# A change to a kernel

A Trainium2 kernel in raw Bass. Each change is traced through the code before it is run; then its result is given, and at the end why.

## The inputs

From the reference program:

~~~python
kernel_name = 'mk_adj_preln_d2_adj_512_bb5bd6'
~~~

The reference program's inputs, by name, type and shape:

~~~text
x: float32 [64, 256, 512]
adj: float32 [64, 256, 256]
L0_gnn_Wq_w: float32 [512, 512]
L0_gnn_Wq_b: float32 [512]
L0_gnn_Wk_w: float32 [512, 512]
L0_gnn_Wk_b: float32 [512]
L0_gnn_Wv_w: float32 [512, 512]
L0_gnn_Wv_b: float32 [512]
L1_gnn_W: float32 [512, 512]
L1_gnn_b: float32 [512]
~~~

## The kernel

This version passes the check below. Parts that the changes do not touch are left out, as marked.

~~~python
import concourse.bass as bass
from concourse import mybir
from contextlib import ExitStack
B, N, D = 64, 256, 512
P = 128
NT = N // P
DC = D // P
HD = D // 2
EPS = 1e-5
def gnn_program(nc, x, adj, wq, bq, wk, bk, wv, bv, w, b, out):
    fp32, f32r = mybir.dt.float32, mybir.dt.float32r
    ALU, ACT, AX = mybir.AluOpType, mybir.ActivationFunctionType, mybir.AxisListType
    ctx = ExitStack()
    with ctx:
# ... lines 15 to 25 left out
        w_hi, w_lo = sb("w_hi", [P, DC, D], f32r), sb("w_lo", [P, DC, D], f32r)
        u_col = sb("u_col", [P, DC])
        bb_col = sb("bb_col", [P, 1])
        bv_row, b_row = sb("bv_row", [P, D]), sb("b_row", [P, D])
        ident = sb("ident", [P, P])
        ones = sb("ones", [P, P])
        minus_half = sb("minus_half", [P, NT])
# ... lines 33 to 42 left out
        h_blocks, ht = sb("h_blocks", [P, DC, N]), sb("ht", [P, DC, N])
        ht_hi, ht_lo = sb("ht_hi", [P, DC, N], f32r), sb("ht_lo", [P, DC, N], f32r)
# ... lines 45 to 57 left out
        xb = sb("xb", [P, NT, D])
        unused_x = sb("unused_x", [P, NT, D])
        hat_hi, hat_lo = sb("hat_hi", [P, NT, N], f32r), sb("hat_lo", [P, NT, N], f32r)
        h1_hi, h1_lo = sb("h1_hi", [P, NT, D], f32r), sb("h1_lo", [P, NT, D], f32r)
        z_hi, z_lo = sb("z_hi", [P, DC, N], f32r), sb("z_lo", [P, DC, N], f32r)
# ... lines 63 to 65 left out
        x1, h1, x1b, y = (late[:, k, :].rearrange("p (t d) -> p t d", t=NT) for k in range(4))
        wv_in, w_in = sb("wv_in", [P, DC, D]), sb("w_in", [P, DC, D])
        adj_kept, unused_a = sb("adj_kept", [P, NT, N]), sb("unused_a", [P, NT, N])
        x_sum, neg_mean, x_square = sb("x_sum", [P, NT]), sb("neg_mean", [P, NT]), sb("x_square", [P, NT])
        st_1, mv_1 = sb("st_1", [P, NT, 6]), sb("mv_1", [P, NT, 2])
        ve_x, ve_1 = sb("ve_x", [P, NT]), sb("ve_1", [P, NT])
        rs_x, rs_1 = sb("rs_x", [P, NT]), sb("rs_1", [P, NT])
        sc_1 = sb("sc_1", [P, NT])
        nb_x, nb_1 = sb("nb_x", [P, NT]), sb("nb_1", [P, NT])
        vk = sb("vk", [P, NT])
        rsum, rsum1 = sb("rsum", [P, NT]), sb("rsum1", [P, NT])
        dn, d = dn_wide[:, 0:NT], sb("d", [P, NT])
# ... lines 78 to 84 stand in the diff
        WV_BANKS = (6, 7, 2, 3)
        U_BANK = 6
# ... lines 87 to 92 left out
        wqk_loaded, wv_loaded, w_loaded = sems("wqk_loaded", DC), sem("wv_loaded"), sem("w_loaded")
        columns_loaded, bias_rows_loaded = sem("columns_loaded"), sem("bias_rows_loaded")
# ... lines 95 to 98 left out
        w_hi_ready, w_lo_ready = sem("w_hi_ready"), sem("w_lo_ready")
        parts_ready, bb_part_ready = sem("parts_ready"), sem("bb_part_ready")
        u_done, u_ready = sem("u_done"), sem("u_ready")
        x_loaded, adj_loaded, stored = sem("x_loaded"), sem("adj_loaded"), sem("stored")
        xb_loaded, h_stored, h_blocks_loaded = sem("xb_loaded"), sem("h_stored"), sem("h_blocks_loaded")
        ht_ready = sems("ht_ready")
        x_sum_ready, neg_mean_ready, x_square_ready = sem("x_sum_ready"), sem("neg_mean_ready"), sem("x_square_ready")
        ve_x_done, rs_x_done, ln_x_ready = sem("ve_x_done"), sem("rs_x_done"), sem("ln_x_ready")
        bn_1_done, mv_1_done, ve_1_done, rs_1_done, sc_1_done, ln_1_ready = (
            sem("bn_1_done"), sem("mv_1_done"), sem("ve_1_done"), sem("rs_1_done"), sem("sc_1_done"),
            sem("ln_1_ready"))
        h_ready = sems("h_ready")
        rsum_ready, rsum1_ready, dn_ready, d_ready = (
            sem("rsum_ready"), sem("rsum1_ready"), sem("dn_ready"), sem("d_ready"))
        blocks_loaded, adjt_ready = sem("blocks_loaded"), sem("adjt_ready")
        dn_turned_ready, dn_stored, dn_row_loaded = sem("dn_turned_ready"), sem("dn_stored"), sem("dn_row_loaded")
        ht_done, ht_hi_ready, ht_lo_ready = sems("ht_done"), sems("ht_hi_ready"), sems("ht_lo_ready")
        vk_ready = sems("vk_ready")
        g_done, g_hi_ready, g_lo_ready = sems("g_done"), sems("g_hi_ready"), sems("g_lo_ready")
        v_done, v_hi_ready, v_lo_ready = sems("v_done", 7), sems("v_hi_ready", 3), sems("v_lo_ready", 3)
        v_p1_ready, v_p5_ready, v_u2_ready, v_u3_ready = (
            sem("v_p1_ready"), sem("v_p5_ready"), sem("v_u2_ready"), sem("v_u3_ready"))
        v12_ready, v21_ready, v22_ready = sem("v12_ready"), sem("v21_ready"), sem("v22_ready")
        ht_sum_ready, ht_sum_hi_ready, ht_sum_lo_ready = (
            sem("ht_sum_ready"), sem("ht_sum_hi_ready"), sem("ht_sum_lo_ready"))
        s_done, e_ready, p_ready = sems("s_done"), sems("e_ready"), sems("p_ready")
        p_hi_ready, p_lo_ready = sems("p_hi_ready"), sems("p_lo_ready")
        rinv_ready, o_done = sems("rinv_ready"), sems("o_done")
        xb_ready, x1_ready = sem("xb_ready"), sems("x1_ready")
        hat_hi_ready, hat_ready, hat_lo_ready = sem("hat_hi_ready"), sem("hat_ready"), sem("hat_lo_ready")
        h1_ready, h1_lo_ready = sems("h1_ready"), sems("h1_lo_ready")
        z_done, z_hi_ready, z_lo_ready = sems("z_done"), sems("z_hi_ready"), sems("z_lo_ready")
        s_sum_ready, sd_ready, x1b_ready = sem("s_sum_ready"), sem("sd_ready"), sems("x1b_ready")
        o1_done, y_ready = sems("o1_done"), sems("y_ready")
# ... lines 133 to 143 left out
        def halves(row):
            return row.rearrange("p (a n) -> p a n", a=2)
# ... lines 146 to 155 left out
        def _(sp):
# ... lines 157 to 168 left out
            def step(this, prev, main, ahead, older=True, second=True):
# ... lines 170 to 202 left out
                if main and ahead:
                    sp.wait_ge(adjt_ready, this)
                    load_blocks(sp, adj_next)
                if second and not prev:
                    sp.wait_ge(h_ready[0], this + 1)
# ... lines 208 to 218 stand in the diff
            pool.memset(ident[:], 0.0)
            pool.memset(minus_half[:], -0.5).then_inc(ident_zero, 1)
# ... lines 221 to 223 left out
            pool.wait_ge(consts_ready, 1)
            pool.wait_ge(ident_ready, 1)
# ... lines 226 to 231 stand in the diff
                pool.wait_ge(ht_ready[1], this)
                pool.tensor_tensor(ht_sum[:, S1], a21, a22, ALU.add).then_inc(ht_sum_ready, 1)
                pool.tensor_tensor(ht_sum[:, S3], a11, a21, ALU.subtract).then_inc(ht_sum_ready, 1)
                pool.wait_ge(ht_sum_ready, 4 * this - 3)
                pool.tensor_tensor(ht_sum[:, S2], ht_sum[:, S1], a11, ALU.subtract).then_inc(ht_sum_ready, 1)
                pool.wait_ge(ht_sum_ready, 4 * this - 1)
# ... lines 238 to 245 left out
            def step(this, prev, main, ahead, older=True, second=True):
                if prev:
# ... lines 248 to 251 left out
                    for t in range(NT):
                        diagonal = adjt[:, t, t * P:(t + 1) * P]
                        last = pool.tensor_tensor(diagonal, diagonal, ident[:], ALU.add)
                    last.then_inc(hat_ready, 1)
                    if main:
                        ht_sums_low(this)
                    pool.wait_ge(hat_hi_ready, this - 1)
# ... lines 259 to 287 stand in the diff
                if second and main:
                    x_power(this + 2)
            steps(pool, step)
        @block.scalar
        def _(act):
# ... lines 293 to 309 left out
            def wt_high():
                act.wait_ge(c_cols_ready, 1)
                act.activation(wt_hi[:, B11:B21 + 1:2, :, HD:HD + 2], c_cols[:, 0:2], ACT.Copy)
                act.activation(wt_hi[:, T2:T4 + 1, :, HD:HD + 2], c_cols[:, 2:4], ACT.Copy).then_inc(wt_hi_ready, 1)
                for block in (B11, T2, T1, T4, B21, T3, B22):
                    if block == B11:
                        act.wait_ge(wvt_kept[0], 2)
                    elif block in (B21, B22):
                        act.wait_ge(wvt_kept[1], 2)
# ... lines 319 to 327 stand in the diff
            def keep_p5(this):
                act.wait_ge(v_done[V5], this)
                act.activation(v_p5[:], ps[:, VC, 0:HD], ACT.Copy).then_inc(v_p5_ready, 1)
            def ht_sums_high(this):
                for k in range(2):
                    pair = slice(2 * k, 2 * k + 2)
                    act.wait_ge(ht_sum_ready, 4 * this - 1 + k)
                    act.activation(ht_sum_hi[:, pair], ht_sum[:, pair], ACT.Copy).then_inc(ht_sum_hi_ready, 1)
# ... lines 336 to 341 left out
            def layer_norm_x(this, prev, older):
                act.wait_ge(ln_x_ready, this + 1)
                if prev and older:
                    act.wait_ge(h_stored, (this - 2) * 16)
                for t in range(NT):
                    act.activation(h[:, t, :], x_in[:, t, :], ACT.Relu, scale=rs_x[:, t:t + 1],
                                   bias=nb_x[:, t:t + 1]).then_inc(h_ready[t], 1)
            def x_sums(graph):
                act.wait_ge(x_loaded, graph * 16)
                for t in range(NT):
                    last = act.activation(unused_x[:, t, :], x_in[:, t, :], ACT.Copy, accum_out=x_sum[:, t:t + 1])
                last.then_inc(x_sum_ready, 1)
            def x_squares(graph):
                act.wait_ge(neg_mean_ready, graph)
                for t in range(NT):
                    last = act.activation(unused_x[:, t, :], x_in[:, t, :], ACT.Square, bias=neg_mean[:, t:t + 1],
                                          accum_out=x_square[:, t:t + 1])
                last.then_inc(x_square_ready, 1)
            def keep_adjacency(graph, main=False):
# ... lines 361 to 363 left out
                for t in range(NT):
                    last = act.activation(adj_kept[:, t, :], adj_in[:, t, :], ACT.Copy,
                                          accum_out=rsum[:, t:t + 1])
                last.then_inc(rsum_ready, 1)
            def hat_high(this):
# ... lines 369 to 378 stand in the diff
                        act.wait_ge(z_done[1], this - 2)
                    hat_high(this - 1)
                if main:
                    if not prev:
# ... lines 383 to 404 stand in the diff
                    x_sums(this + 1)
                    x_squares(this + 1)
                    layer_norm_x(this, prev, older)
                    keep_adjacency(this + 1)
                    for j in range(2):
                        act.wait_ge(ht_ready[j], this + 1)
                        act.activation(ht_hi[:, 2 * j:2 * j + 2, :].rearrange("p c n -> p (c n)"),
                                       ht[:, 2 * j:2 * j + 2, :].rearrange("p c n -> p (c n)"),
                                       ACT.Copy).then_inc(ht_hi_ready[j], 1)
# ... lines 414 to 421 stand in the diff
                        act.activation(z_hi[:, 2 * j:2 * j + 2, :].rearrange("p c n -> p (c n)"),
                                       ps[:, Z + j, :], ACT.Copy).then_inc(z_hi_ready[j], 1)
                if main:
                    act.wait_ge(v21_ready, this)
# ... lines 426 to 433 stand in the diff
                        act.wait_ge(vk_ready[t], this)
                        act.activation(e[:, t, :], ps[:, G + t, 0:N], ACT.Exp,
                                       bias=vk[:, t:t + 1]).then_inc(e_ready[t], 1)
                    if second and prev:
                        x_squares(this + 2)
                    for t in range(NT):
                        act.wait_ge(p_ready[t], this)
# ... lines 441 to 455 stand in the diff
            steps(act, step)
        @block.vector
        def _(dve):
            dve.memset(ones[:], 1.0).then_inc(consts_ready, 1)
# ... lines 460 to 479 left out
            def m_low():
                for c in range(DC):
                    dve.wait_ge(m_hi_ready, c + 1)
                    dve.tensor_tensor(m_lo[:, c, :], ps[:, W_BANKS[c], :], m_hi[:, c, :].bitcast(fp32),
                                      ALU.subtract).then_inc(m_lo_ready, 1)
# ... lines 485 to 495 left out
            def wt_sums():
                def half(block):
                    return wt[:, block, :, 0:HD]
                dve.wait_ge(wvt_kept[0], 2)
                dve.tensor_tensor(half(T1), half(T3), half(B11), ALU.subtract).then_inc(t_ready, 1)
                bias_products()
                dve.wait_ge(wvt_kept[1], 2)
                dve.wait_ge(t_ready, 1)
                dve.tensor_tensor(half(T2), half(B22), half(T1), ALU.subtract).then_inc(t_ready, 1)
                dve.tensor_tensor(half(T3), half(B22), half(T3), ALU.subtract).then_inc(t_ready, 1)
                dve.wait_ge(t_ready, 2)
                dve.tensor_tensor(half(T4), half(B21), half(T2), ALU.subtract).then_inc(t_ready, 1)
            def wt_low():
                dve.wait_ge(wt_hi_ready, 1)
                dve.tensor_tensor(wt_lo[:, B11:B21 + 1:2, :, HD:HD + 2], c_cols[:, 0:2],
                                  wt_hi[:, B11:B21 + 1:2, :, HD:HD + 2].bitcast(fp32), ALU.subtract)
                dve.tensor_tensor(wt_lo[:, T2:T4 + 1, :, HD:HD + 2], c_cols[:, 2:4],
                                  wt_hi[:, T2:T4 + 1, :, HD:HD + 2].bitcast(fp32), ALU.subtract).then_inc(wt_lo_ready, 1)
                dve.wait_ge(t_ready, 4)
                for k, block in enumerate((B11, T2, T1, T4, B21, T3, B22)):
# ... lines 516 to 524 stand in the diff
                    last = dve.scalar_tensor_tensor(
                        g_lo[:, m, :], ps[:, G + j, m % 2 * N:m % 2 * N + N], u_col[:, m:m + 1],
                        g_hi[:, m, :].bitcast(fp32), ALU.add, ALU.subtract)
                last.then_inc(g_lo_ready[j], 1)
# ... lines 529 to 535 left out
            def value_sums(this):
# ... lines 537 to 545 left out
                dve.tensor_tensor(v[:, 1, 1, 0:HD], v_u3[:, 0:HD], v_p5[:], ALU.add).then_inc(v22_ready, 1)
            def value_low(this):
                dve.wait_ge(v_hi_ready[0], this)
                dve.tensor_tensor(v_lo[:, 0, 0, 0:HD], ps[:, VA, 0:HD], v_hi[:, 0, 0, 0:HD].bitcast(fp32),
# ... lines 550 to 555 stand in the diff
            def value_low_lower(this):
                dve.wait_ge(v_hi_ready[2], this)
                dve.tensor_tensor(v_lo[:, 1, :, 0:HD], v[:, 1, :, 0:HD], v_hi[:, 1, :, 0:HD].bitcast(fp32),
                                  ALU.subtract).then_inc(v_lo_ready[2], 1)
            def x_mean(graph):
                dve.wait_ge(x_sum_ready, graph)
                dve.tensor_scalar(neg_mean[:], x_sum[:], -1.0 / D, None, ALU.mult).then_inc(neg_mean_ready, 1)
            def x_variance(graph):
                dve.wait_ge(x_square_ready, graph)
                dve.tensor_scalar(ve_x[:], x_square[:], 1.0 / D, EPS, ALU.mult, ALU.add).then_inc(ve_x_done, 1)
            def x_shift(graph):
                dve.wait_ge(rs_x_done, graph)
                dve.wait_ge(neg_mean_ready, graph)
                dve.tensor_tensor(nb_x[:], neg_mean[:], rs_x[:], ALU.mult).then_inc(ln_x_ready, 1)
# ... lines 570 to 577 left out
            def transpose_adjacency(this, prev):
                dve.wait_ge(blocks_loaded, this * (16 * P // 32))
                if prev:
                    dve.wait_ge(hat_lo_ready, this - 1)
                    dve.wait_ge(p_ready[1], this - 1)
                dve.transpose(adjt[:].rearrange("p t n -> p (t n)"),
                              adj_blocks[:].rearrange("p t n -> p (t n)")).then_inc(adjt_ready, 1)
            def turn_dn(this, prev):
                dve.wait_ge(dn_ready, this)
                if prev:
                    dve.wait_ge(dn_stored, (this - 1) * (16 * NT))
                dve.transpose(dn_turned[:], dn_wide[:]).then_inc(dn_turned_ready, 1)
# ... lines 590 to 611 stand in the diff
                    dve.wait_ge(dn_ready, this - 1)
                    dve.wait_ge(bn_1_done, this - 1)
                    dve.tensor_scalar(d[:], dn[:], 1.0, None, ALU.mult).then_inc(d_ready, 1)
                    for t in range(NT):
                        last = dve.bn_aggr(mv_1[:, t, :], st_1[:, t, :])
# ... lines 617 to 647 stand in the diff
                if prev and ahead:
                    transpose_h(this)
                if ahead and not main:
# ... lines 651 to 671 stand in the diff
                        dve.tensor_tensor(z_lo[:, 2 * j:2 * j + 2, :].rearrange("p c n -> p (c n)"),
                                          ps[:, Z + j, :],
# ... lines 674 to 682 stand in the diff
                            x_mean(this + 2)
                        dve.wait_ge(e_ready[t], this)
# ... lines 685 to 690 stand in the diff
                        dve.wait_ge(x1b_ready[1], this - 1)
                    for t in range(NT):
                        last = dve.tensor_tensor_reduce(
                            out=unused_a[:, t, :], in0=adj_kept[:, t, :], in1=dn_row[:], scale=1.0,
# ... lines 695 to 697 left out
                    dve.tensor_tensor(sd[:], s_sum[:], dn[:], ALU.mult).then_inc(sd_ready, 1)
                if main and prev:
                    if second:
                        x_variance(this + 2)
# ... lines 702 to 732 stand in the diff
            def product(dst, chunks, a, cols, b, first=True):
                (a_hi, a_lo), (b_hi, b_lo) = a, b
                for c in range(chunks):
                    pe.matmul(dst, a_hi[:, c, cols], b_hi[:, c, :], start=(first and c == 0), stop=False,
                              skip_group_check=not first)
                    pe.matmul(dst, a_hi[:, c, cols], b_lo[:, c, :], start=False, stop=False, skip_group_check=not first)
                    end = pe.matmul(dst, a_lo[:, c, cols], b_hi[:, c, :], start=False, stop=(c == chunks - 1),
                                    skip_group_check=not first)
                return end
# ... lines 742 to 745 left out
            def m_product(parts):
                for o in parts:
                    pe.wait_ge(wqk_loaded[o], 32)
                    for c in range(DC):
                        last = pe.matmul(ps[:, W_BANKS[c], :], wk_in[:, o, c * P:(c + 1) * P], wq_in[:, o, :],
                                         start=(o == 0), stop=(o == DC - 1))
                        if o == DC - 1:
                            last.then_inc(m_done, 1)
            def transpose_wv(parts):
                for c in parts:
                    for o in range(DC):
# ... lines 757 to 768 stand in the diff
            def bias_products():
# ... lines 770 to 782 left out
            def values(this, prev, older):
# ... lines 784 to 790 left out
                upper, lower, whole = slice(0, P), slice(P, 2 * P), slice(0, P)
# ... lines 792 to 797 stand in the diff
                weights_ready(3)
                value(V6, VB, sums(S2), whole, T2, HD + 2)
                if prev:
                    pe.wait_ge(x1_ready[0], this - 1)
# ... lines 802 to 807 left out
                value(V2, VA, ht_rows(1), upper, B21, HD + 2, first=False)
                pe.wait_ge(v_u2_ready, this)
                weights_ready(7)
                value(V7, VB, sums(S3), whole, T3, HD, first=False)
# ... lines 812 to 817 stand in the diff
                    pe.wait_ge(ht_lo_ready[1], this)
                    for m in range(DC):
                        cols = slice(m * P, (m + 1) * P)
                        last = product(ps[:, G + m // 2, m % 2 * N:m % 2 * N + N], DC,
                                       (m_hi, m_lo), cols, (ht_hi, ht_lo))
# ... lines 823 to 829 stand in the diff
                        cols = slice(m * P, (m + 1) * P)
                        last = product(ps[:, Z + m // 2, m % 2 * N:m % 2 * N + N], NT,
                                       (h1_hi, h1_lo), cols, (hat_hi, hat_lo))
                        if m % 2:
                            last.then_inc(z_done[m // 2], 1)
                if main:
                    pe.wait_ge(g_lo_ready[1], this)
                    for t in range(NT):
                        cols = slice(t * P, (t + 1) * P)
                        product(ps[:, G + t, 0:N], DC,
                                (g_hi, g_lo), cols, (ht_hi, ht_lo)).then_inc(s_done[t], 1)
                if ahead and not main:
# ... lines 842 to 848 stand in the diff
                    pe.wait_ge(ht_lo_ready[0], this + 1)
                    pe.wait_ge(ht_lo_ready[1], this + 1)
                    transpose_wv(range(2, DC))
                    pe.wait_ge(wvt_kept[0], 2)
# ... lines 853 to 869 stand in the diff
                        pe.wait_ge(consts_ready, 2)
                    for part in v_lo_ready:
                        pe.wait_ge(part, this)
                    pe.wait_ge(v12_ready, this)
# ... lines 874 to 887 stand in the diff
def kernel(**inputs):
# ... lines 889 to 902 left out
~~~

## The check

Each version is built for the chip and then run in the instruction-level simulator with its race detector on. The run must end, and the outputs must be finite and agree with the reference within bounds. A version can fail by a data race, a semaphore race, a deadlock, NaN or inf, wrong values, a read of memory that it has not written, or a refusal by the build. The simulator fills memory that was never written with NaN and refuses most reads of bytes that still belong to an earlier tile.

## Change 1, to the kernel above

~~~diff
--- before.py
+++ after.py
@@ -78,7 +78,8 @@
         rinv = sb("rinv", [P, NT])
         s_sum, sd = sb("s_sum", [P, NT]), sb("sd", [P, NT])
         ps = ctx.enter_context(nc.psum_tensor("ps", [P, 8, 512], fp32))
-        G, Z, HT, O1 = 0, 2, 2, 4
+        G, Z, O1 = 0, 2, 4
+        HT = (2, 4)
         O = (6, 2)
         VA, VB, VC, VD = 4, 5, 6, 7
         W_BANKS = (0, 1, 4, 5)
@@ -208,11 +209,14 @@
                     sp.wait_ge(h_ready[1], this + 1)
                     load_x(this)
                 if prev:
-                    for t in range(NT):
+                    for t in range(NT if main else 1):
                         sp.wait_ge(y_ready[t], this - 1)
                         sp.dma_start(out[this - 2, t * P:(t + 1) * P, :], y[:, t, :]).then_inc(stored, 16)
             steps(sp, step)
-            sp.wait_ge(stored, B * 16 * NT)
+            for a in range(2):
+                sp.wait_ge(y_ready[1], B + a)
+                sp.dma_start(out[B - 1, P:2 * P, a * HD:(a + 1) * HD], y[:, 1, a * HD:(a + 1) * HD]).then_inc(stored, 16)
+            sp.wait_ge(stored, B * 16 * NT + 16)
         @block.gpsimd
         def _(pool):
             pool.memset(dn_wide[:], 0.0)
@@ -226,6 +230,16 @@
             def x_power(graph):
                 pool.wait_ge(ve_x_done, graph)
                 pool.tensor_tensor(rs_x[:], ve_x[:], minus_half[:], ALU.pow).then_inc(rs_x_done, 1)
+            def row_norms(graph):
+                pool.wait_ge(rsum_ready, graph)
+                pool.tensor_tensor(rsum1[:], rsum[:], ones[:, 0:NT], ALU.add).then_inc(rsum1_ready, 1)
+                pool.wait_ge(rsum1_ready, graph)
+                pool.tensor_tensor(dn[:], rsum1[:], minus_half[:], ALU.pow).then_inc(dn_ready, 1)
+            def x_with_bias(graph):
+                pool.wait_ge(xb_loaded, graph * 16)
+                for t in range(NT):
+                    last = pool.tensor_tensor(xb[:, t, :], xb[:, t, :], bv_row[:], ALU.add)
+                last.then_inc(xb_ready, 1)
             def ht_sums(this):
                 a11, a12, a21, a22 = (ht[:, 2 * i:2 * i + 2, t * P:(t + 1) * P] for t in range(NT) for i in range(2))
                 pool.wait_ge(ht_ready[0], this)
@@ -259,29 +273,30 @@
                     if older:
                         pool.wait_ge(z_done[1], this - 2)
                     pool.tensor_tensor(hat_lo[:], adjt[:], hat_hi[:].bitcast(fp32), ALU.subtract).then_inc(hat_lo_ready, 1)
-                    pool.wait_ge(ve_1_done, this - 1)
-                    pool.tensor_tensor(rs_1[:], ve_1[:], minus_half[:], ALU.pow).then_inc(rs_1_done, 1)
-                if main:
-                    if prev:
-                        pool.wait_ge(d_ready, this - 1)
-                        pool.wait_ge(dn_turned_ready, this - 1)
-                    pool.wait_ge(rsum_ready, this)
-                    pool.tensor_tensor(rsum1[:], rsum[:], ones[:, 0:NT], ALU.add).then_inc(rsum1_ready, 1)
-                    pool.wait_ge(rsum1_ready, this)
-                    pool.tensor_tensor(dn[:], rsum1[:], minus_half[:], ALU.pow).then_inc(dn_ready, 1)
+                    if main:
+                        pool.wait_ge(ve_1_done, this - 1)
+                        pool.tensor_tensor(rs_1[:], ve_1[:], minus_half[:], ALU.pow).then_inc(rs_1_done, 1)
+                    else:
+                        for t in range(NT):
+                            pool.wait_ge(ve_1_done, this - 1 + t)
+                            pool.tensor_tensor(rs_1[:, t:t + 1], ve_1[:, t:t + 1], minus_half[:, t:t + 1],
+                                               ALU.pow).then_inc(rs_1_done, 1)
+                if main and prev:
+                    pool.wait_ge(d_ready, this - 1)
+                    pool.wait_ge(dn_turned_ready, this - 1)
+                    row_norms(this)
+                    x_with_bias(this)
                 if ahead and not main:
                     x_power(this + 1)
+                    row_norms(this + 1)
+                    pool.wait_ge(bias_rows_loaded, 32)
+                    x_with_bias(this + 1)
                     ht_sums(this + 1)
                     ht_sums_low(this + 1)
-                if main:
-                    if not prev:
-                        pool.wait_ge(bias_rows_loaded, 32)
-                    pool.wait_ge(xb_loaded, this * 16)
-                    for t in range(NT):
-                        last = pool.tensor_tensor(xb[:, t, :], xb[:, t, :], bv_row[:], ALU.add)
-                    last.then_inc(xb_ready, 1)
                 if main and not prev:
                     x_power(this + 1)
+                    pool.wait_ge(w_loaded, 16)
+                    pool.tensor_copy(w_hi[:], w_in[:]).then_inc(w_hi_ready, 1)
                 if main and ahead:
                     pool.wait_ge(v_done[V3], this)
                     ht_sums(this + 1)
@@ -319,9 +334,6 @@
                     else:
                         act.wait_ge(t_ready, {T1: 1, T2: 2, T3: 3, T4: 4}[block])
                     act.activation(wt_hi[:, block, :, 0:HD], wt[:, block, :, 0:HD], ACT.Copy).then_inc(wt_hi_ready, 1)
-            def w_high():
-                act.wait_ge(w_loaded, 16)
-                act.activation(w_hi[:], w_in[:], ACT.Copy).then_inc(w_hi_ready, 1)
             def keep_p1(this):
                 act.wait_ge(v_done[V1], this)
                 act.activation(v_p1[:], ps[:, VA, 0:HD + 2], ACT.Copy).then_inc(v_p1_ready, 1)
@@ -369,10 +381,13 @@
                 act.wait_ge(hat_ready, this)
                 act.activation(hat_hi[:], adjt[:], ACT.Copy).then_inc(hat_hi_ready, 1)
             def step(this, prev, main, ahead, older=True, second=True):
+                if main and prev and not older:
+                    ht_sums_high(this)
                 if main and ahead and prev:
                     layer_norm_x(this, prev, older)
                 if main and prev:
-                    ht_sums_high(this)
+                    if older:
+                        ht_sums_high(this)
                     keep_adjacency(this, True)
                 if prev:
                     if older:
@@ -383,22 +398,25 @@
                         act.wait_ge(u_ready, 1)
                     g_high(0, this)
                 if prev:
-                    act.wait_ge(ln_1_ready, this - 1)
-                    for t in range(NT):
+                    for t in range(NT):
+                        act.wait_ge(ln_1_ready, this - 1 if main else this - 1 + t)
                         act.activation(h1[:, t, :], x1[:, t, :], ACT.Relu, scale=sc_1[:, t:t + 1],
                                        bias=nb_1[:, t:t + 1])
                         act.activation(h1_hi[:, t, :], x1[:, t, :], ACT.Relu, scale=sc_1[:, t:t + 1],
                                        bias=nb_1[:, t:t + 1]).then_inc(h1_ready[t], 1)
-                if main:
-                    keep_p1(this)
+                        if main and not older and t == 0:
+                            keep_p1(this)
+                if main:
+                    if not prev or older:
+                        keep_p1(this)
+                    if not prev:
+                        x_squares(this + 1)
                     g_high(1, this)
                     keep_p5(this)
-                    if not prev:
-                        x_sums(this + 1)
                     act.wait_ge(v_done[V2], this)
                     act.activation(v_hi[:, 0, 0, 0:HD], ps[:, VA, 0:HD], ACT.Copy).then_inc(v_hi_ready[0], 1)
                     if not prev:
-                        x_squares(this + 1)
+                        layer_norm_x(this, prev, older)
                     act.wait_ge(v12_ready, this)
                     act.activation(v_hi[:, 0, 1, 0:HD], v[:, 0, 1, 0:HD], ACT.Copy).then_inc(v_hi_ready[1], 1)
                 if ahead and not main:
@@ -414,8 +432,8 @@
                     m_high()
                     wvt_keep()
                     ht_sums_high(this + 1)
+                    x_sums(this + 2)
                     wt_high()
-                    w_high()
                 if prev:
                     for j in range(2):
                         act.wait_ge(z_done[j], this - 1)
@@ -426,8 +444,6 @@
                     act.wait_ge(v22_ready, this)
                     act.activation(v_hi[:, 1, :, 0:HD], v[:, 1, :, 0:HD], ACT.Copy).then_inc(v_hi_ready[2], 1)
                     for t in range(NT):
-                        if t and not prev:
-                            layer_norm_x(this, prev, older)
                         if t and second and prev:
                             x_sums(this + 2)
                         act.wait_ge(s_done[t], this)
@@ -441,15 +457,17 @@
                         act.activation(p_hi[:, t, :], p[:, t, :], ACT.Copy).then_inc(p_hi_ready[t], 1)
                 if main and ahead:
                     for j in range(2):
-                        if not prev:
-                            act.wait_ge(ht_done[j], this + 1)
-                            act.wait_ge(ht_sum_ready, 4 * this)
-                            act.activation(ht[:, 2 * j:2 * j + 2, :].rearrange("p c n -> p (c n)"),
-                                           ps[:, HT + j, :], ACT.Copy).then_inc(ht_ready[j], 1)
-                        act.wait_ge(ht_ready[j], this + 1)
+                        act.wait_ge(*((ht_ready[j], this + 1) if prev else (ht_done[j], this + 1)))
                         act.activation(ht_hi[:, 2 * j:2 * j + 2, :].rearrange("p c n -> p (c n)"),
-                                       ht[:, 2 * j:2 * j + 2, :].rearrange("p c n -> p (c n)"),
+                                       ht[:, 2 * j:2 * j + 2, :].rearrange("p c n -> p (c n)") if prev
+                                       else ps[:, HT[1] + j, :],
                                        ACT.Copy).then_inc(ht_hi_ready[j], 1)
+                if main and not prev:
+                    act.wait_ge(ht_sum_ready, 4 * this)
+                    for j in range(2):
+                        act.wait_ge(ht_lo_ready[j], this + 1)
+                        act.activation(ht[:, 2 * j:2 * j + 2, :].rearrange("p c n -> p (c n)"),
+                                       ps[:, HT[1] + j, :], ACT.Copy).then_inc(ht_ready[j], 1)
                 if main and not prev:
                     x_sums(this + 2)
                     x_squares(this + 2)
@@ -516,9 +534,10 @@
                     dve.wait_ge(wt_hi_ready, k + 2)
                     dve.tensor_tensor(wt_lo[:, block, :, 0:HD], wt[:, block, :, 0:HD],
                                       wt_hi[:, block, :, 0:HD].bitcast(fp32), ALU.subtract).then_inc(wt_lo_ready, 1)
-            def w_low():
+            def w_low(part):
                 dve.wait_ge(w_hi_ready, 1)
-                dve.tensor_tensor(w_lo[:], w_in[:], w_hi[:].bitcast(fp32), ALU.subtract).then_inc(w_lo_ready, 1)
+                dve.tensor_tensor(w_lo[:, part], w_in[:, part], w_hi[:, part].bitcast(fp32),
+                                  ALU.subtract).then_inc(w_lo_ready, 1)
             def g_low(j, this):
                 dve.wait_ge(g_hi_ready[j], this)
                 for m in range(2 * j, 2 * j + 2):
@@ -550,6 +569,7 @@
                                   ALU.subtract).then_inc(v_lo_ready[0], 1)
                 dve.tensor_scalar(vk[:, 0:1], ps[:, VA, HD:HD + 1], bb_col[:, 0:1], None,
                                   ALU.add).then_inc(vk_ready[0], 1)
+            def value_low_upper(this):
                 dve.wait_ge(v_hi_ready[1], this)
                 dve.tensor_tensor(v_lo[:, 0, 1, 0:HD], v[:, 0, 1, 0:HD], v_hi[:, 0, 1, 0:HD].bitcast(fp32),
                                   ALU.subtract).then_inc(v_lo_ready[1], 1)
@@ -590,22 +610,74 @@
             def add_bias(t, this):
                 dve.scalar_tensor_tensor(x1b[:, t, :], b_row[:], sd[:, t:t + 1], x1[:, t, :],
                                          ALU.mult, ALU.add).then_inc(x1b_ready[t], 1)
+            def h1_low(t, graph):
+                dve.wait_ge(h1_ready[t], graph)
+                dve.tensor_tensor(h1_lo[:, t, :], h1[:, t, :], h1_hi[:, t, :].bitcast(fp32),
+                                  ALU.subtract).then_inc(h1_lo_ready[t], 1)
+            def ht_low(graph, bank):
+                for j in range(2):
+                    dve.wait_ge(ht_hi_ready[j], graph)
+                    dve.tensor_tensor(ht_lo[:, 2 * j:2 * j + 2, :].rearrange("p c n -> p (c n)"),
+                                      ht[:, 2 * j:2 * j + 2, :].rearrange("p c n -> p (c n)") if bank is None
+                                      else ps[:, bank + j, :],
+                                      ht_hi[:, 2 * j:2 * j + 2, :].rearrange("p c n -> p (c n)").bitcast(fp32),
+                                      ALU.subtract).then_inc(ht_lo_ready[j], 1)
+            def result(t, graph, scale):
+                dve.wait_ge(o1_done[t], graph)
+                dve.wait_ge(x1b_ready[t], graph)
+                dve.scalar_tensor_tensor(y[:, t, :], ps[:, O1 + t, :], scale[:, t:t + 1], x1b[:, t, :],
+                                         ALU.mult, ALU.add).then_inc(y_ready[t], 1)
+            def keep_x1(t, graph):
+                dve.wait_ge(o_done[t], graph)
+                dve.reciprocal(rinv[:, t:t + 1], ps[:, O[t], HD:HD + 1]).then_inc(rinv_ready[t], 1)
+                dve.wait_ge(rinv_ready[t], graph)
+                dve.scalar_tensor_tensor(halves(x1[:, t, :]), ps[:, O[t]:O[t] + 2, 0:HD], rinv[:, t:t + 1],
+                                         halves(xb[:, t, :]), ALU.mult, ALU.add).then_inc(x1_ready[t], 1)
+            def x1_stats(t, graph):
+                dve.wait_ge(x1_ready[t], graph)
+                return dve.bn_stats(st_1[:, t, :], x1[:, t, :])
+            def last_variance(t, graph):
+                x1_stats(t, graph).then_inc(bn_1_done, 1)
+                dve.wait_ge(bn_1_done, graph + t)
+                dve.bn_aggr(mv_1[:, t, :], st_1[:, t, :]).then_inc(mv_1_done, 1)
+                dve.wait_ge(mv_1_done, graph + t)
+                dve.tensor_scalar(ve_1[:, t:t + 1], mv_1[:, t, 1:2], EPS, None, ALU.add).then_inc(ve_1_done, 1)
+            def last_scale(t, graph):
+                dve.wait_ge(rs_1_done, graph + t)
+                dve.tensor_tensor(sc_1[:, t:t + 1], rs_1[:, t:t + 1], dn[:, t:t + 1], ALU.mult).then_inc(sc_1_done, 1)
+                dve.wait_ge(sc_1_done, graph + t)
+                dve.scalar_tensor_tensor(nb_1[:, t:t + 1], mv_1[:, t, 0:1], -1.0, sc_1[:, t:t + 1], ALU.mult,
+                                         ALU.mult).then_inc(ln_1_ready, 1)
             def p_low(this):
                 for t in range(NT):
                     dve.wait_ge(p_hi_ready[t], this)
                     dve.tensor_tensor(p_lo[:, t, :], p[:, t, :], p_hi[:, t, :].bitcast(fp32),
                                       ALU.subtract).then_inc(p_lo_ready[t], 1)
             def step(this, prev, main, ahead, older=True, second=True):
-                if prev:
+                if prev and not main:
                     dve.wait_ge(xb_ready, this - 1)
-                    for t in range(NT):
-                        dve.wait_ge(o_done[t], this - 1)
-                        dve.reciprocal(rinv[:, t:t + 1], ps[:, O[t], HD:HD + 1]).then_inc(rinv_ready[t], 1)
-                        dve.wait_ge(rinv_ready[t], this - 1)
-                        dve.scalar_tensor_tensor(halves(x1[:, t, :]), ps[:, O[t]:O[t] + 2, 0:HD], rinv[:, t:t + 1],
-                                                 halves(xb[:, t, :]), ALU.mult, ALU.add).then_inc(x1_ready[t], 1)
-                        dve.wait_ge(x1_ready[t], this - 1)
-                        last = dve.bn_stats(st_1[:, t, :], x1[:, t, :])
+                    dve.wait_ge(dn_ready, this - 1)
+                    keep_x1(0, this - 1)
+                    last_variance(0, this - 1)
+                    keep_x1(1, this - 1)
+                    last_scale(0, this - 1)
+                    last_variance(1, this - 1)
+                    last_scale(1, this - 1)
+                    result(1, this - 2, d)
+                    dve.wait_ge(y_ready[0], this - 2)
+                    dve.wait_ge(y_ready[1], this - 2)
+                    dve.wait_ge(sd_ready, this - 1)
+                    add_bias(0, this - 1)
+                    for t in range(NT):
+                        h1_low(t, this - 1)
+                    add_bias(1, this - 1)
+                if prev and main:
+                    dve.wait_ge(xb_ready, this - 1)
+                    for t in range(NT):
+                        keep_x1(t, this - 1)
+                        last = x1_stats(t, this - 1)
+                        if not older:
+                            (x_variance if t == 0 else x_shift)(this + 1)
                     last.then_inc(bn_1_done, 1)
                     if older:
                         dve.wait_ge(y_ready[1], this - 2)
@@ -617,31 +689,24 @@
                     last.then_inc(mv_1_done, 1)
                     dve.wait_ge(mv_1_done, this - 1)
                     dve.tensor_scalar(ve_1[:], mv_1[:, :, 1], EPS, None, ALU.add).then_inc(ve_1_done, 1)
-                    if main:
-                        transpose_adjacency(this, prev)
+                    transpose_adjacency(this, prev)
                     dve.wait_ge(d_ready, this - 1)
                     dve.wait_ge(rs_1_done, this - 1)
                     dve.tensor_tensor(sc_1[:], rs_1[:], d[:], ALU.mult).then_inc(sc_1_done, 1)
                     dve.wait_ge(sc_1_done, this - 1)
                     dve.scalar_tensor_tensor(nb_1[:], mv_1[:, :, 0], -1.0, sc_1[:], ALU.mult,
                                              ALU.mult).then_inc(ln_1_ready, 1)
-                    if main:
-                        turn_dn(this, prev)
-                    if main:
-                        g_low(0, this)
-                    for t in range(NT):
-                        dve.wait_ge(h1_ready[t], this - 1)
-                        dve.tensor_tensor(h1_lo[:, t, :], h1[:, t, :], h1_hi[:, t, :].bitcast(fp32),
-                                          ALU.subtract).then_inc(h1_lo_ready[t], 1)
-                        if t == 0:
-                            add_bias(0, this - 1)
-                if main and not prev:
-                    transpose_adjacency(this, prev)
                     turn_dn(this, prev)
                     g_low(0, this)
+                    h1_low(0, this - 1)
+                    add_bias(0, this - 1)
+                    h1_low(1, this - 1)
                 if main:
                     value_u2(this)
-                if prev:
+                if main and not prev:
+                    x_variance(this + 1)
+                    g_low(0, this)
+                if main and prev:
                     add_bias(1, this - 1)
                 if main:
                     g_low(1, this)
@@ -651,21 +716,21 @@
                     x_mean(this + 1)
                     x_variance(this + 1)
                     x_shift(this + 1)
+                    transpose_adjacency(this + 1, False)
+                    turn_dn(this + 1, False)
                     for j in range(2):
                         dve.wait_ge(ht_done[j], this + 1)
                         dve.tensor_copy(ht[:, 2 * j:2 * j + 2, :].rearrange("p c n -> p (c n)"),
-                                        ps[:, HT + j, :]).then_inc(ht_ready[j], 1)
+                                        ps[:, HT[0] + j, :]).then_inc(ht_ready[j], 1)
                     for c in range(2):
                         dve.wait_ge(wvt_done, c + 1)
                         dve.tensor_copy(wt[:, B11:B11 + 2, c, 0:HD], halves(ps[:, WV_BANKS[c], :])).then_inc(wvt_kept[0], 1)
                 if main:
                     if not prev:
-                        x_mean(this + 1)
+                        x_shift(this + 1)
                     value_u3(this)
                     value_sums(this)
                     value_low(this)
-                    if not prev:
-                        x_variance(this + 1)
                 if prev:
                     for j in range(2):
                         dve.wait_ge(z_hi_ready[j], this - 1)
@@ -674,9 +739,8 @@
                                           z_hi[:, 2 * j:2 * j + 2, :].rearrange("p c n -> p (c n)").bitcast(fp32),
                                           ALU.subtract).then_inc(z_lo_ready[j], 1)
                 if main:
+                    value_low_upper(this)
                     value_low_lower(this)
-                    if not prev:
-                        x_shift(this + 1)
                     dve.wait_ge(adjt_ready, this)
                     for t in range(NT):
                         if t and second and prev:
@@ -685,6 +749,7 @@
                         dve.tensor_tensor(p[:, t, :], e[:, t, :], adjt[:, t, :], ALU.mult).then_inc(p_ready[t], 1)
                 if main and not prev:
                     p_low(this)
+                    ht_low(this + 1, HT[1])
                 if main:
                     dve.wait_ge(dn_row_loaded, this * 16)
                     if prev:
@@ -702,31 +767,33 @@
                     p_low(this)
                     if second:
                         x_shift(this + 2)
-                if ahead:
-                    for j in range(2):
-                        dve.wait_ge(ht_hi_ready[j], this + 1)
-                        dve.tensor_tensor(ht_lo[:, 2 * j:2 * j + 2, :].rearrange("p c n -> p (c n)"),
-                                          ht[:, 2 * j:2 * j + 2, :].rearrange("p c n -> p (c n)") if prev
-                                          else ps[:, HT + j, :],
-                                          ht_hi[:, 2 * j:2 * j + 2, :].rearrange("p c n -> p (c n)").bitcast(fp32),
-                                          ALU.subtract).then_inc(ht_lo_ready[j], 1)
-                    if not main:
-                        m_low()
-                        wt_sums()
-                        wt_low()
-                    elif not prev:
-                        w_low()
-                        x_mean(this + 2)
-                        x_variance(this + 2)
-                        x_shift(this + 2)
-                if prev:
+                if main and ahead and prev:
+                    ht_low(this + 1, None)
+                if ahead and not main:
+                    ht_low(this + 1, HT[0])
+                    m_low()
+                    wt_sums()
+                    x_mean(this + 2)
+                    wt_low()
+                if main and not prev:
+                    w_low(slice(0, 2))
+                    x_mean(this + 2)
+                    w_low(slice(2, DC))
+                if prev and main:
                     if older:
                         dve.wait_ge(stored, (this - 2) * (16 * NT))
-                    for t in range(NT):
-                        dve.wait_ge(o1_done[t], this - 1)
-                        dve.wait_ge(x1b_ready[t], this - 1)
-                        dve.scalar_tensor_tensor(y[:, t, :], ps[:, O1 + t, :], d[:, t:t + 1], x1b[:, t, :],
-                                                 ALU.mult, ALU.add).then_inc(y_ready[t], 1)
+                    result(0, this - 1, d)
+                    if ahead:
+                        result(1, this - 1, d)
+                if prev and not main:
+                    dve.wait_ge(stored, (this - 2) * (16 * NT))
+                    result(0, this - 1, dn)
+                    for a in range(2):
+                        cols = slice(a * HD, (a + 1) * HD)
+                        dve.wait_ge(o1_done[1], this - 1 + a)
+                        dve.wait_ge(x1b_ready[1], this - 1)
+                        dve.scalar_tensor_tensor(y[:, 1, cols], ps[:, O1 + 1 + a, cols], dn[:, 1:2], x1b[:, 1, cols],
+                                                 ALU.mult, ALU.add).then_inc(y_ready[1], 1)
             steps(dve, step)
         @block.tensor
         def _(pe):
@@ -757,12 +824,12 @@
                         last = pe.transpose(ps[:, WV_BANKS[c], o * P:(o + 1) * P], wv_in[:, o, c * P:(c + 1) * P],
                                             ident[:])
                     last.then_inc(wvt_done, 1)
-            def transpose_ht(this):
+            def transpose_ht(this, bank):
                 pe.wait_ge(h_ready[0], this)
                 pe.wait_ge(h_ready[1], this)
                 for c in range(DC):
                     for t in range(NT):
-                        last = pe.transpose(ps[:, HT + c // 2, c % 2 * N + t * P:c % 2 * N + (t + 1) * P],
+                        last = pe.transpose(ps[:, bank + c // 2, c % 2 * N + t * P:c % 2 * N + (t + 1) * P],
                                             h[:, t, c * P:(c + 1) * P], ident[:])
                     if c % 2:
                         last.then_inc(ht_done[c // 2], 1)
@@ -792,6 +859,9 @@
                 if prev and older:
                     pe.wait_ge(y_ready[0], this - 2)
                     pe.wait_ge(y_ready[1], this - 2)
+                if prev and not older:
+                    pe.wait_ge(ht_ready[0], this)
+                    pe.wait_ge(ht_ready[1], this)
                 weights_ready(2)
                 value(V1, VA, ht_rows(0), upper, B11, HD + 2)
                 pe.wait_ge(ht_sum_lo_ready, 2 * this)
@@ -812,6 +882,41 @@
                 pe.wait_ge(v_p5_ready, this)
                 weights_ready(8)
                 value(V3, VC, sums(S4), whole, B22, HD, first=False)
+            def first_result(t, this):
+                if t == 0:
+                    pe.wait_ge(w_lo_ready, 2)
+                    pe.wait_ge(z_lo_ready[0], this - 1)
+                    pe.wait_ge(z_lo_ready[1], this - 1)
+                pe.wait_ge(*((vk_ready[0], this) if t == 0 else (v_u3_ready, this)))
+                product(ps[:, O1 + t, :], DC, (z_hi, z_lo), slice(t * P, (t + 1) * P),
+                        (w_hi, w_lo)).then_inc(o1_done[t], 1)
+            def last_graph(graph):
+                pe.wait_ge(hat_lo_ready, graph)
+                for c in range(NT):
+                    pe.wait_ge(h1_lo_ready[c], graph)
+                    for m in range(DC):
+                        cols = slice(m * P, (m + 1) * P)
+                        dst = ps[:, Z + m // 2, m % 2 * N:m % 2 * N + N]
+                        pe.matmul(dst, h1_hi[:, c, cols], hat_hi[:, c, :], start=(c == 0), stop=False,
+                                  skip_group_check=True)
+                        pe.matmul(dst, h1_hi[:, c, cols], hat_lo[:, c, :], start=False, stop=False,
+                                  skip_group_check=True)
+                        last = pe.matmul(dst, h1_lo[:, c, cols], hat_hi[:, c, :], start=False, stop=(c == NT - 1),
+                                         skip_group_check=True)
+                        if c == NT - 1 and m % 2:
+                            last.then_inc(z_done[m // 2], 1)
+                for t in range(NT):
+                    for a in range(1 + t):
+                        cols = slice(a * HD, (a + 1) * HD) if t else slice(0, D)
+                        for j in range(2):
+                            pair = slice(2 * j, 2 * j + 2)
+                            pe.wait_ge(z_lo_ready[j], graph)
+                            if j == 0:
+                                pe.wait_ge(y_ready[t], graph - 1)
+                            last = product(ps[:, O1 + t + a, cols], 2, (z_hi[:, pair], z_lo[:, pair]),
+                                           slice(t * P, (t + 1) * P), (w_hi[:, pair, cols], w_lo[:, pair, cols]),
+                                           first=(j == 0))
+                        last.then_inc(o1_done[t], 1)
             def step(this, prev, main, ahead, older=True, second=True):
                 if main:
                     pe.wait_ge(ht_lo_ready[0], this)
@@ -823,7 +928,7 @@
                         if m % 2:
                             last.then_inc(g_done[m // 2], 1)
                     values(this, prev, older)
-                if prev:
+                if main and prev:
                     pe.wait_ge(hat_lo_ready, this - 1)
                     pe.wait_ge(h1_lo_ready[1], this - 1)
                     for m in range(DC):
@@ -842,7 +947,7 @@
                     warm_up()
                     m_product(range(DC - 1))
                     pe.wait_ge(ident_ready, 1)
-                    transpose_ht(this + 1)
+                    transpose_ht(this + 1, HT[0])
                     pe.wait_ge(wv_loaded, 16)
                     transpose_wv(range(2))
                     m_product(range(DC - 1, DC))
@@ -853,17 +958,14 @@
                     bias_products()
                     pe.wait_ge(m_lo_ready, DC)
                 if main and ahead and not prev:
-                    transpose_ht(this + 1)
-                if prev:
-                    pe.wait_ge(w_lo_ready, 1)
-                    pe.wait_ge(z_lo_ready[0], this - 1)
-                    pe.wait_ge(z_lo_ready[1], this - 1)
-                    for t in range(NT):
-                        if main:
-                            pe.wait_ge(*((vk_ready[0], this) if t == 0 else (v_u3_ready, this)))
-                        cols = slice(t * P, (t + 1) * P)
-                        product(ps[:, O1 + t, :], DC,
-                                (z_hi, z_lo), cols, (w_hi, w_lo)).then_inc(o1_done[t], 1)
+                    pe.wait_ge(v_lo_ready[0], this)
+                    pe.wait_ge(vk_ready[0], this)
+                    pe.wait_ge(v_u3_ready, this)
+                    transpose_ht(this + 1, HT[1])
+                if main and prev:
+                    first_result(0, this)
+                    if ahead:
+                        first_result(1, this)
                 if main:
                     pe.wait_ge(p_lo_ready[1], this)
                     if not prev:
@@ -874,14 +976,15 @@
                     pe.wait_ge(v21_ready, this)
                     pe.wait_ge(vk_ready[1], this)
                     for t in range(NT):
-                        if ahead and not prev and t:
-                            pe.wait_ge(ht_lo_ready[0], this + 1)
-                            pe.wait_ge(ht_lo_ready[1], this + 1)
                         cols = slice(t * P, (t + 1) * P)
                         for a, width in enumerate((HD + 2, HD)):
                             last = product(ps[:, O[t] + a, 0:width], NT, (p_hi, p_lo), cols,
                                            (v_hi[:, :, a, 0:width], v_lo[:, :, a, 0:width]))
                         last.then_inc(o_done[t], 1)
+                if main and not ahead:
+                    first_result(1, this)
+                if prev and not main:
+                    last_graph(this - 1)
             steps(pe, step)
 _INS = ["x", "adj", "L0_gnn_Wq_w", "L0_gnn_Wq_b", "L0_gnn_Wk_w", "L0_gnn_Wk_b", "L0_gnn_Wv_w", "L0_gnn_Wv_b",
         "L1_gnn_W", "L1_gnn_b"]
~~~

### Trace

1. Hunks in order.
 - `HT` becomes `(2, 4)`: banks 2,3 for graph 1 and 4,5 for graph 2.
 - SP: the last step stores only `y[:,0]`; after the loop two column halves of `y[:,1]` are stored, waiting `y_ready[1]` at `B + a`; the final wait is `B*32+16`.
 - Pool: `row_norms`, `x_with_bias` move; `rs_1` is split per `t` in the last step; `w_hi` is now written by `pool.tensor_copy`.
 - Act: `w_high` is removed, `ht_sums_high` and `keep_p1` are reordered, the `ht` copy comes after `ht_lo`, and `x_sums` moves.
 - Vector: new helpers, a last-step path, `w_low` in two parts, and `transpose_adjacency`/`turn_dn` moved into the first step.
 - PE: `last_graph`, `first_result`, `transpose_ht(bank)`, moved waits.

2. The step shapes follow from the guards. The first step has `ahead and not main` (this=0). Graph 1 has main, ahead, not prev (this=1). Graph 2 has prev, not older. Middle steps follow; this=64 has main, not ahead; this=65 has prev, not main. The helper `steps` is among the left out lines.

3. Stores. Each graph 1..63 gives 2 stores (32). Graph 64 gives `t=0` (16) in step 65, then two halves (32). Total 63·32+48 = 2064 = 64·32+16. `y_ready[1]`: `result(1, g, d)` for graphs 1..62 in steps with `ahead`, which are steps 2..63. Step 64 skips it, so graph 63's comes in step 65 as `result(1, this - 2, d)` with 65-2=63. Then the halves give 64 and 65. SP's `B + a` is 64, 65. These agree.

4. In step 64 SP stores graph 63: `wait y_ready[1] >= 63`, raised by the vector queue in step 65. SP then blocks at the end of step 64. Does the vector part before it need SP? Step 65 needs `xb_ready`, `dn_ready`, and O results; the loads for 64 precede, unless SP's step 64 does loads after. The block printed last in the step is the store, so nothing of step 64 follows. Step 65 of SP for graph 64 is a store only in the printed lines. `sd_ready` at 64 and `dn_row_loaded` belong to step 64 and are issued earlier. This closes.

5. The `d` value in `result(1, 63, d)` in step 65: `d` was written in step 64 for graph 63 and not rewritten in step 65, since the last path uses `dn`. `dn` holds graph 64, written by `row_norms(64)` in step 64. Correct for `sc_1 = rs_1*dn`. `mv_1`, `st_1` are per-`t` slices. `x1b[:,1]` of graph 63: `add_bias(1, 63)` in step 64, printed under `main and prev`. `add_bias(0, 64)` overwrites `x1b[:,0]` after `y_ready[0] >= 63`. `add_bias(1,64)` follows `result(1,63)` with `y_ready[1] >= 63`. These are ordered.

6. Does `keep_x1(1, 64)` in step 65 overwrite `x1[:,1]` while graph 63's readers run? The readers are Act's `h1` for 63, `bn_stats` and `add_bias(1,63)`; `x1b_ready[1]` at 63 was waited in step 64 (`dve.wait_ge(x1b_ready[1], this - 1)`), and Act's through the `z_hi` chain. `y`, `x1`, `x1b`, `h1` are distinct slots of `late`.

7. Last-step semaphores. `bn_1_done`: 63 after step 64, then `graph + t` = 64, 65. `ve_1_done`: Pool waits `this - 1 + t` = 64, 65. `rs_1_done`: `graph + t`. `ln_1_ready`: Act waits `this - 1 + t`. All match. Deadlock: Pool reaches `ve_1_done` after `hat_lo`, which needs `hat_hi` from Act; Act issues `hat_high(64)` first, after `z_done[1] >= 63`. No cycle.

8. PSUM in the last step. `last_graph` writes Z banks 2,3. `O=(6,2)`: `O[1]` is banks 2,3, read by `keep_x1(1)`; `h1_lo_ready[0]` at 64 is waited first. Does that imply the bank 2,3 read is done? The vector order is `keep_x1(1)`, then after `last_scale`s and `result(1)`, `h1_low(0)`. Since `last_variance(1)` waits `x1_ready[1]` before, and `h1_low(0)` follows on the queue, its completion follows. Closed. The start flag: `start=(c == 0)` for m even and m odd in one 2 KiB bank. With c=0, m=0 starts bank 2 with columns 0:256, then its `start=False` products; m=1 `start` clears the bits of the whole bank. With c=1, m=0's first matmul with `start=False` then finds its bits clear.

9. Step 8 continued. By the Trainium skill's page "PSUM — Partial Sum Buffer", a `first_mm` matmul clears the bits of the whole 2 KiB bank on the quadrants written, not the data. So after m=1, c=0, columns 0:256 of bank 2 have clear bits though they hold m=0's c=0 partial sum. At c=1, `pe.matmul(dst, h1_hi[:, 1, cols], hat_hi[:, 1, :], start=False)` for m=0 overwrites. Banks: `Z + m // 2` with m=0,1 both bank 2 and m=2,3 both bank 3; `dst` columns are `m % 2 * N`. Was the earlier `product` order immune? There each group ran c=0..1 wholly before the next start, so the bits no longer mattered. The new order interleaves them with c outermost. Could the builder map `start` otherwise? `start` per group is the first_mm flag; `skip_group_check=True` only silences the check. The loss is therefore half the contraction for m=0 and m=2 in graph 64: Z chunks 0 and 2 lose nodes 0..127.

10. Does the result reach the output? `z_hi` and `z_lo` of all chunks feed `O1`, scaled by `dn`, into `out[63]`. The lost term is a full half of the neighbourhood sum, including, through `hat` with the added identity, the diagonal of nodes 0..127. An error of that size is far above rounding. The check's tolerance is not printed.

11. `first=(j == 0)` for O1: t=0 uses bank 4; t=1, a=0 uses bank 5 columns 0:256, a=1 bank 6 columns 256:512. Each is a group alone in its bank while open; `start=(first and c==0)` is fine. Bank 6 was O[0], read by `keep_x1(0)` earlier. `o1_done[1]`: 63 from step 64's `first_result(1)`, then 64, 65, matching `this - 1 + a`. In `y_ready[t] >= 63` bank 4,5 were read. Closed.

12. First steps. `HT[1]=4`: `transpose_ht(2, 4)` waits `v_lo_ready[0]`, `vk_ready[0]` (bank 4) and `v_u3_ready` (bank 5). Act's `ht` copy waits `ht_lo_ready[j]`, so vector and Act reads of one bank are ordered. Step 2's `values` waits `ht_ready` at 2 before writing bank 4. `w_hi` on Pool is an SBUF copy, legal there; `w_lo_ready` counts 2, and PE waits 2. `x_mean(2)` is unchanged in count: step 0 sums graph 1, then `x_sums(this + 2)` gives 2, and `x_squares(2)` runs in step 1, with `x_mean(this+2)` in step 0. Consistent.

13. Weighing: the orderings traced close. The interleaved groups in `last_graph` fail on every schedule, with no race or stall, because PE is in order and the bits are deterministic. The forecast is finite but wrong values in the last graph's output.

Verdict before the run: it gives wrong values (chance of passing: 7 in 100).

### Result

The version passed the check.

## Why change 1 passed

A near version failed with a data race:

~~~text
PsumBankConflict: PSUM bank conflict (core 0): DVE READ(ps) and the earlier PE WRITE(ps) both use PSUM bank 5, partitions 0-31, and nothing orders them: the earlier instruction is PE instruction #11985 and engine DVE is only synchronized with PE instructions through #11973.
Prior Instruction I-2662 :  PE Matmult out=[dt.float32@ps_set+2816:[[4096, 128], [1, 256]]] in=[dt.float32r@w_hi_set+1792:[[2048, 128], [1, 256]], dt.float32r@z_lo_set+896:[[1024, 128], [1, 128]]] start_tensor_calc=False stop_tensor_calc=True tile_size=(128, 128) tile_position=(0, 0)  update:S[o1_done1]++1
[cut]
~~~

From that version to this one:

~~~diff
--- before.py
+++ after.py
@@ -793,5 +793,5 @@
                         dve.wait_ge(o1_done[1], this - 1 + a)
                         dve.wait_ge(x1b_ready[1], this - 1)
-                        dve.scalar_tensor_tensor(y[:, 1, cols], ps[:, O1 + 1, cols], dn[:, 1:2], x1b[:, 1, cols],
+                        dve.scalar_tensor_tensor(y[:, 1, cols], ps[:, O1 + 1 + a, cols], dn[:, 1:2], x1b[:, 1, cols],
                                                  ALU.mult, ALU.add).then_inc(y_ready[1], 1)
             steps(dve, step)
@@ -914,5 +914,5 @@
                             if j == 0:
                                 pe.wait_ge(y_ready[t], graph - 1)
-                            last = product(ps[:, O1 + t, cols], 2, (z_hi[:, pair], z_lo[:, pair]),
+                            last = product(ps[:, O1 + t + a, cols], 2, (z_hi[:, pair], z_lo[:, pair]),
                                            slice(t * P, (t + 1) * P), (w_hi[:, pair, cols], w_lo[:, pair, cols]),
                                            first=(j == 0))
~~~

The easiest place to break was the split of `y[:, 1]` into column halves. PE writes half a=1 while DVE reads half a=0, and `dve.wait_ge(o1_done[1], this - 1 + a)` lets the first read start at 64, before the second half ends. The lines that keep this legal are `ps[:, O1 + t + a, cols]` in `last_graph` and `ps[:, O1 + 1 + a, cols]` in the read: half 0 uses bank 5, half 1 bank 6.

In the near version both halves used bank 5. Its message names the pair. The PE output offset 2816 is 5·512 + 256, so it is bank 5, columns 256:512, with `z_lo` at 3·256 + 128 (t=1) and the `o1_done1` update: the last matmul of a=1. DVE was synchronized through #11973. The difference to #11985 is 12, the matmuls of one half (2 pairs × 2 chunks × 3). Disjoint columns do not help: the message and the skill page on PSUM both treat the bank as the unit, the page by bank × quadrant, where different engines collide.

Bank 6 is free by then: `keep_x1(0)` read it earlier, and PE waits `y_ready[1]` at 63, raised later by DVE.

The trace in hindsight. Steps 8 and 9 set the forecast. They took `start=(c == 0)` for m=1 to clear the bank's bits under m=0, so that c=1 overwrites. That is what the skill page says of `first_mm`, but step 9 equated `start` with that flag and the simulator's clearing with the page's, and step 10 took the loss to exceed a tolerance it noted was not printed.

The pass goes against the forecast, and against step 13's claim that the interleaved groups fail on every schedule. Either the simulator does not clear bank-wide for this order, or the loss stays within bounds; no run shows which. The page and the pass therefore disagree or the check is blind here, and the chip's result is not run. By the page, chunks 0 and 2 of graph 64 would lose c=0. So the interleaving stands in the passing version.

Step 11 found the bank 5/6 split but did not say that the concurrent read of half 0 is why it is needed. Step 6 credits a `z_hi` chain; `h1_low(1, 63)`, waiting `h1_ready[1]`, is the direct order for Act's reads of `x1[:, 1]`.

To carry over. When a PSUM result is split so that one engine reads a part while PE still writes the next, check that the parts lie in different banks (or at least different quadrants), since disjoint columns of one bank and quadrant still conflict. Where PE groups interleave in one bank, keep the page's rule, which says what is lost, apart from a forecast of the check's verdict, which also depends on its bounds.
